# A change to a kernel

A Trainium2 kernel in raw Bass. Each change is traced through the code before it is run; then its result is given, and at the end why.

## The inputs

The reference program's inputs, by name, type and shape:

~~~text
x: float32 [2, 1024, 256]
ctx_512: float32 [2, 64, 128]
g_xattn: float32 [2]
g_ffn: float32 [2]
L0_xattn_ln1_g: float32 [256]
L0_xattn_ln1_b: float32 [256]
L0_xattn_ln2_g: float32 [256]
L0_xattn_ln2_b: float32 [256]
L0_xattn_a1_wq: float32 [16, 256, 32]
L0_xattn_a1_wk: float32 [16, 256, 32]
L0_xattn_a1_wv: float32 [16, 256, 32]
L0_xattn_a1_li1_w: float32 [512, 256]
L0_xattn_a1_li1_b: float32 [256]
L0_xattn_a1_lnx_g: float32 [256]
L0_xattn_a1_lnx_b: float32 [256]
L0_xattn_a1_lny_g: float32 [256]
L0_xattn_a1_lny_b: float32 [256]
L0_xattn_a1_ln3_g: float32 [256]
L0_xattn_a1_ln3_b: float32 [256]
L0_xattn_a1_li2_w: float32 [256, 1024]
L0_xattn_a1_li2_b: float32 [1024]
L0_xattn_a1_li3_w: float32 [1024, 256]
L0_xattn_a1_li3_b: float32 [256]
L0_xattn_a2_wq: float32 [16, 256, 32]
L0_xattn_a2_wk: float32 [16, 128, 32]
L0_xattn_a2_wv: float32 [16, 128, 32]
L0_xattn_a2_li1_w: float32 [512, 256]
L0_xattn_a2_li1_b: float32 [256]
L0_xattn_a2_lnx_g: float32 [256]
L0_xattn_a2_lnx_b: float32 [256]
L0_xattn_a2_lny_g: float32 [128]
L0_xattn_a2_lny_b: float32 [128]
L0_xattn_a2_ln3_g: float32 [256]
L0_xattn_a2_ln3_b: float32 [256]
L0_xattn_a2_li2_w: float32 [256, 1024]
L0_xattn_a2_li2_b: float32 [1024]
L0_xattn_a2_li3_w: float32 [1024, 256]
L0_xattn_a2_li3_b: float32 [256]
L0_ffn_wqkv: float32 [2, 256, 1536]
L0_ffn_q_scale: float32 [2, 64]
L0_ffn_k_scale: float32 [2, 64]
L0_ffn_wo: float32 [2, 512, 256]
L0_ffn_ln_g: float32 [2, 256]
L0_ffn_ln_b: float32 [2, 256]
L0_ffn_w1: float32 [2, 256, 1364]
L0_ffn_b1: float32 [2, 1364]
L0_ffn_w2: float32 [2, 682, 256]
L0_ffn_b2: float32 [2, 256]
L1_xattn_Wq: float32 [256, 256]
L1_xattn_bq: float32 [256]
L1_xattn_Wk: float32 [128, 256]
L1_xattn_bk: float32 [256]
L1_xattn_Wv: float32 [128, 256]
L1_xattn_bv: float32 [256]
L1_xattn_Wo: float32 [256, 256]
L1_xattn_bo: float32 [256]
L1_ffn_norm_weight: float32 [256]
L1_ffn_router_weight: float32 [16, 256]
L1_ffn_router_bias: float32 [16]
L1_ffn_fc1_weight: float32 [16, 1024, 256]
L1_ffn_fc1_bias: float32 [16, 1024]
L1_ffn_fc2_weight: float32 [16, 256, 1024]
L1_ffn_fc2_bias: float32 [16, 256]
~~~

## The kernel

This version passes the check below. Parts that the changes do not touch are left out, as marked.

~~~python
def build(nc, io, out):
    import concourse.bass as bass
    from concourse import mybir
    from collections import namedtuple
    from contextlib import ExitStack
    F32, F16, BF16, U32, I32 = mybir.dt.float32, mybir.dt.float16, mybir.dt.bfloat16, mybir.dt.uint32, mybir.dt.int32
    ALU = mybir.AluOpType
    ACT = mybir.ActivationFunctionType
    X = mybir.AxisListType.X
    P = 128
    B, N, D = io["x"].shape
    TOK = B * N
    NT = TOK // P
    TPB = N // P
    J = 4
    G = NT // J
    GW = J * P
    KD = D // P
    EPS = 1e-5
    def signals(phase, names):
        sems = []
        for n in names.split():
            sems.append(nc.alloc_semaphore(f"{phase}_{n.lstrip('@')}"))
            if not n.startswith("@"):
                nc.gpsimd.sem_inc(sems[-1], 1)
        nc.all_engine_barrier()
        return namedtuple("Signals", names.replace("@", ""))(*sems)
# ... lines 28 to 30 left out
    def sb(name, shape, dt=F32, where=None):
        return (where or stack).enter_context(nc.sbuf_tensor(name, shape, dt))
# ... lines 33 to 38 left out
    with stack:
        xres = sb("xres", [P, NT, D])
        x0res = sb("x0res", [P, NT, D])
        ident = sb("ident", [P, P])
        eps = sb("eps", [P, 2])
        power = sb("power", [P, 2 * J])
# ... lines 45 to 132 left out
        with ExitStack() as c:
# ... lines 134 to 159 left out
            with nc.Block() as block:
# ... lines 161 to 297 left out
                def _(act):
                    def root_x(g):
# ... lines 300 to 302 left out
                        act.activation(sd1[:], mo1[:, :, 1], ACT.Sqrt, bias=eps[:, 1:2], scale=1.0 + EPS).then_inc(s.root1, 1)
# ... lines 304 to 308 left out
                    def affine(g):
# ... lines 310 to 312 left out
                        for k in range(KD):
                            act.activation(xTs[g % 2][:, k, :], zps[k][:], ACT.Identity, bias=aff[:, 1, k:k + 1],
                                           scale=aff[:, 0, k:k + 1]).then_inc(s.affine_done, 1)
                        for k in range(KD):
                            act.activation(yTs[g % 2][:, k, :], zps[k][:], ACT.Identity, bias=aff[:, 3, k:k + 1],
                                           scale=aff[:, 2, k:k + 1]).then_inc(s.affine_done, 1)
                    def high_part(g, n):
# ... lines 320 to 323 left out
                        act.activation(parts[:, t, 0, m, :], pps[n % 6][:], ACT.Copy,
                                       scale=SCALE1 if t == 0 else 1.0).then_inc(s.hi_done, 1)
# ... lines 326 to 351 left out
                def _(pe):
                    def turn(g):
                        pe.wait_ge(s.h_done, g * J + J)
# ... lines 355 to 358 left out
                        for k in range(KD):
                            for j in range(J):
                                mm = pe.transpose(zps[k][:, j * P:(j + 1) * P], h[:, j, k * P:(k + 1) * P], ident[:])
                        mm.then_inc(s.zT_done, 1)
                    def project(g, n):
                        pe.wait_ge(s.affine_done, g * 4 + (2 if n < 4 else 4))
                        last = g * 12 + n - 6
                        if last >= 0:
                            if last % 12 < 8:
                                pe.wait_ge(s.lo_done, last // 12 * 8 + last % 12 + 1)
                            else:
                                pe.wait_ge(s.v_done, last // 12 * 4 + last % 12 - 7)
                        if g == 0 and n % 4 == 0:
                            pe.wait_ge((s.wq_in, s.wk_in, s.wv_in)[n // 4], 16)
                        for k in range(KD):
                            if n < 4:
                                mm = pe.matmul(pps[n % 6][:], wq[:, k, n * P:(n + 1) * P], xTs[g % 2][:, k, :],
                                               start=(k == 0), stop=(k == KD - 1))
                            elif n < 8:
                                mm = pe.matmul(pps[n % 6][:], wk[:, k, (n - 4) * P:(n - 3) * P], yTs[g % 2][:, k, :],
                                               start=(k == 0), stop=(k == KD - 1))
                            else:
                                mm = pe.matmul(pps[n % 6][:], yTs[g % 2][:, k, (n - 8) * P:(n - 7) * P], wv[:, k, :],
                                               start=(k == 0), stop=(k == KD - 1))
                        mm.then_inc(s.proj_done, 1)
                    turn(0)
                    for g in range(G):
                        for n in range(12):
                            project(g, n)
# ... lines 388 to 390 left out
        with ExitStack() as c:
            QUAD = 4
            QUADS = B * H1 // QUAD
            UNITS = QUADS * TPB * QUAD
            prob = sb("prob", [P, 3, N], F32, c)
            probT = sb("probT", [P, 6, N], F32, c)
            after = sb("after", [P, P], F32, c)
            negmax = sb("negmax", [P, 4], F32, c)
            rowsum = sb("rowsum", [P, 2, QUAD], F32, c)
            rinv = sb("rinv", [P, 2, QUAD], F32, c)
            rwide = sb("rwide", [P, 2, QUAD, D1], F32, c)
            rT = sb("rT", [P, 2, P], F32, c)
            slots = [ps(f"sps{i}", [P, N], c) for i in range(4)]
            def place(n):
                return n // (QUAD * TPB), n // QUAD % TPB, n % QUAD
            def blocks(n):
                return TPB - place(n)[1]
            def evac_parts(n):
                j, total = place(n)[2], blocks(n)
                if total <= 4:
                    return [("act" if j % 2 else "dve", 0, total)]
                low, high = ("dve", "act") if total == TPB else ("act", "dve")
                return [(low, 0, 4), (high, 4, total)]
            def evacuated(who, n):
                return sum(part[0] == who for m in range(n + 1) for part in evac_parts(m))
            def home(tile):
                nxt = tile * QUAD + QUAD
                return 0 if nxt < UNITS and blocks(nxt) <= 4 else QUAD - 1
            s = signals("a1a", "@cleared @after_ready @scores @max_done @exp_done @masked "
                        "@turned @evac_act @evac_dve @rinv_done @widened @r_turned @rT_done @pv_done @out_done @next_in")
            with nc.Block() as block:
                @block.sync
                def _(sp):
                    load_quad(sp, 1)
                    next_count = t1_ahead(sp, s.next_in) + x2_ahead(sp, s.next_in)
                    for quad in range(2, QUADS):
                        sp.wait_ge(s.scores, QUAD * TPB * (quad - 1))
# ... lines 428 to 430 left out
                def _(pe):
                    def score(n):
                        quad, i, j = place(n)
                        buf = quad % 2 * QUAD + j
                        if i == 0:
                            pe.wait_ge(landed[buf], 128 * (quad // 2 + 1))
                        for half in range(2):
                            if n >= 4:
                                for who, lo, _ in evac_parts(n - 4):
                                    if lo // 4 == half:
                                        pe.wait_ge(s.evac_act if who == "act" else s.evac_dve, evacuated(who, n - 4))
                            if half == 1 and j == QUAD - 1 and n > QUAD and home(n // QUAD - 1) == QUAD - 1:
                                pe.wait_ge(s.out_done, n // QUAD)
                            if half == 1 and j == 0 and n > QUAD and home(n // QUAD - 2) == 0:
                                pe.wait_ge(s.out_done, n // QUAD - 1)
                            mm = pe.matmul(slots[n % 4][:, half * 512:(half + 1) * 512], qs[:, buf, i * P:(i + 1) * P],
                                           ks[:, buf, half * 512:(half + 1) * 512], start=True, stop=True)
                        mm.then_inc(s.scores, 1)
                    def turn(n):
                        i, total = place(n)[1], blocks(n)
                        pe.wait_ge(s.exp_done, n + 1)
                        for at in range(total):
                            t = i + 1 + at if at < total - 1 else i
                            mm = pe.transpose(slots[n % 4][:, at * P:(at + 1) * P], prob[:, n % 3, t * P:(t + 1) * P], ident[:])
                        mm.then_inc(s.turned, 1)
                    def weigh(tile):
                        last = tile * QUAD + QUAD - 1
                        quad, i, _ = place(last)
                        total = blocks(last)
                        acc = slots[home(tile)]
# ... lines 461 to 466 stand in the diff
                                pe.wait_ge(s.masked, last + 1)
                            for j in range(QUAD):
                                mm = pe.matmul(acc[j * D1:(j + 1) * D1, 512:512 + P], vres[:, quad * QUAD + j, t, :],
# ... lines 470 to 478 stand in the diff
                        turn(n)
                        if n % QUAD == 0 and n > 0:
                            weigh(n // QUAD - 1)
                        if n + 3 < UNITS:
                            score(n + 3)
                    weigh(UNITS // QUAD - 1)
                @block.vector
                def _(dve):
                    def row_max(n):
                        dve.wait_ge(s.scores, n + 1)
                        if n >= 4:
                            dve.wait_ge(s.exp_done, n - 3)
                        dve.tensor_reduce(negmax[:, n % 4:n % 4 + 1], slots[n % 4][:], X, ALU.max, negate=True).then_inc(s.max_done, 1)
                    def evacuate(n):
                        for who, lo, hi in evac_parts(n):
                            if who == "dve":
                                dve.wait_ge(s.turned, n + 1)
                                if n >= 6:
                                    dve.wait_ge(s.pv_done, (n - 6) // QUAD + 1)
                                dve.tensor_copy(probT[:, n % 6, lo * P:hi * P], slots[n % 4][:, lo * P:hi * P]).then_inc(s.evac_dve, 1)
                    def inverse(tile):
                        dve.wait_ge(s.exp_done, tile * QUAD + QUAD)
                        if tile >= 2:
                            dve.wait_ge(s.widened, tile - 1)
                        dve.reciprocal(rinv[:, tile % 2, :], rowsum[:, tile % 2, :]).then_inc(s.rinv_done, 1)
                    def output(tile):
                        quad, i, _ = place(tile * QUAD)
                        dve.wait_ge(s.pv_done, tile + 1)
                        dve.wait_ge(s.rT_done, tile + 1)
                        dve.tensor_tensor(ores[:, quad, i * P:(i + 1) * P], slots[home(tile)][:, 512:512 + P], rT[:, tile % 2, :],
# ... lines 509 to 511 left out
                    for n in range(UNITS):
                        if n + 2 < UNITS:
                            row_max(n + 2)
                        if n % QUAD == QUAD - 1:
                            inverse(n // QUAD)
                        evacuate(n)
                        if n % QUAD == 0 and n > 0:
                            output(n // QUAD - 1)
                    output(UNITS // QUAD - 1)
                @block.scalar
                def _(act):
                    def exponent(n):
                        tile = n // QUAD
                        act.wait_ge(s.max_done, n + 1)
                        if n >= 3:
                            act.wait_ge(s.turned, n - 2)
                        if n % QUAD == 0 and tile >= 2:
                            act.wait_ge(s.rinv_done, tile - 1)
                        act.activation(prob[:, n % 3, :], slots[n % 4][:], ACT.Exp, bias=negmax[:, n % 4:n % 4 + 1],
                                       accum_out=rowsum[:, tile % 2, n % QUAD:n % QUAD + 1]).then_inc(s.exp_done, 1)
                    def evacuate(n):
                        for who, lo, hi in evac_parts(n):
                            if who == "act":
                                act.wait_ge(s.turned, n + 1)
                                if n >= 6:
                                    act.wait_ge(s.pv_done, (n - 6) // QUAD + 1)
                                act.copy(probT[:, n % 6, lo * P:hi * P], slots[n % 4][:, lo * P:hi * P]).then_inc(s.evac_act, 1)
                    def inverses(tile):
                        act.wait_ge(s.r_turned, tile + 1)
                        if tile >= 2:
                            act.wait_ge(s.out_done, tile - 1)
                        act.copy(rT[:, tile % 2, :], slots[home(tile)][:, 512 + P:512 + 2 * P]).then_inc(s.rT_done, 1)
                    exponent(0)
                    for n in range(UNITS):
                        if n + 1 < UNITS:
                            exponent(n + 1)
                        evacuate(n)
                        if n % QUAD == 0 and n > 0:
                            inverses(n // QUAD - 1)
                    inverses(UNITS // QUAD - 1)
                @block.gpsimd
                def _(pool):
# ... lines 554 to 558 left out
                    for n in range(UNITS):
                        tile, total = n // QUAD, blocks(n)
                        if n % QUAD == QUAD - 1:
                            pool.wait_ge(s.rinv_done, tile + 1)
                            if tile >= 2:
                                pool.wait_ge(s.r_turned, tile - 1)
                            pool.tensor_copy(rwide[:, tile % 2, :, :],
                                             rinv[:, tile % 2, :].unsqueeze(2).to_broadcast([P, QUAD, D1])).then_inc(s.widened, 1)
                        who = evac_parts(n)[-1][0]
                        pool.wait_ge(s.evac_act if who == "act" else s.evac_dve, evacuated(who, n))
# ... lines 569 to 574 left out
        def attention_tail(phase, weights, out_T, finish):
# ... lines 576 to 578 left out
            with ExitStack() as c:
# ... lines 580 to 583 left out
                zT = sb(phase + "zT", [P, KD, GW], F32, c)
                hT = sb(phase + "hT", [P, FC, GW], F32, c)
# ... lines 586 to 590 left out
                var = sb(phase + "var", [P, 2, J], F32, c)
                rs1 = sb(phase + "rs1", [P, J], F32, c)
                rs2 = sb(phase + "rs2", [P, J], F32, c)
                tps = [ps(f"{phase}tps{i}", [P, GW], c) for i in range(4)]
                p1 = [ps(f"{phase}p1{i}", [P, 2, D], c) for i in range(2)]
                p3 = [ps(f"{phase}p3{i}", [P, 2, D], c) for i in range(2)]
                s = signals(phase, "@base_done @p1_done @x1_done @stats1 @moments1 @var1 @rstd1 @z_done @z_turned @zT_done "
                            "@h_done @gelu_done @sum1 @sum2 @p3_done @y_done @gated @stats2 @moments2 @var2 @rstd2 @scaled @x_out")
                with nc.Block() as block:
                    @block.gpsimd
                    def _(pool):
                        def base(g):
                            if g > 0:
                                pool.wait_ge(s.x1_done, g * 2)
                            for j in range(J):
                                pool.tensor_tensor(xb[:, j, :], x0res[:, g * J + j, :], b1[:], ALU.add).then_inc(s.base_done, 1)
                        def inverse1(g):
                            pool.wait_ge(s.moments1, g * J + J)
                            pool.tensor_scalar(var[:, 0, :], mom1[:, :, 1], EPS, None, ALU.add).then_inc(s.var1, 1)
# ... lines 610 to 612 left out
                            pool.tensor_tensor(rs1[:], var[:, 0, :], power[:, 0:J], ALU.pow).then_inc(s.rstd1, 1)
# ... lines 614 to 622 left out
                        def inverse2(g, q):
                            two = slice(2 * q, 2 * q + 2)
                            pool.wait_ge(s.moments2, g * J + 2 * q + 2)
                            pool.tensor_scalar(var[:, 1, two], mom2[:, two, 1], EPS, None, ALU.add).then_inc(s.var2, 1)
# ... lines 627 to 629 left out
                            pool.tensor_tensor(rs2[:, two], var[:, 1, two], power[:, 0:2], ALU.pow).then_inc(s.rstd2, 1)
# ... lines 631 to 644 left out
                    def _(dve):
                        def hidden_input(g):
                            dve.wait_ge(s.base_done, g * J + J)
# ... lines 648 to 650 left out
                            for q in range(2):
                                dve.wait_ge(s.p1_done, g * J + 2 * q + 2)
# ... lines 653 to 657 left out
                            for j in range(J):
                                dve.wait_ge(s.stats1, g * J + j + 1)
                                dve.bn_aggr(mom1[:, j, :], stat1[:, j, :]).then_inc(s.moments1, 1)
                            dve.wait_ge(s.rstd1, g + 1)
# ... lines 662 to 666 left out
                        def result(g):
# ... lines 668 to 670 left out
                            for q in range(2):
# ... lines 672 to 676 left out
                                if finish == "gate":
                                    for j in two:
                                        t = g * J + j
                                        dve.scalar_tensor_tensor(out=xres[:, t, :], in0=y[:, j, :], scalar=gate[:, 0:1],
                                                                 in1=xres[:, t, :], op0=ALU.mult, op1=ALU.add).then_inc(s.gated, 1)
                                for j in two:
                                    if finish == "gate":
                                        dve.wait_ge(s.gated, g * J + j + 1)
                                        dve.bn_stats(stat2[:, j, :], xres[:, g * J + j, :]).then_inc(s.stats2, 1)
# ... lines 686 to 712 left out
                    def _(act):
                        for g in range(G):
                            if g > 0:
                                act.wait_ge(s.h_done, g * FC)
                            for k in range(KD):
                                act.wait_ge(s.z_turned, g * KD + k + 1)
                                act.activation(zT[:, k, :], tps[k][:], ACT.Identity, bias=aff[:, 1, k:k + 1],
                                               scale=aff[:, 0, k:k + 1]).then_inc(s.zT_done, 1)
# ... lines 721 to 776 left out
        def cross_attention(phase, H, DK, src, res, weights, affine, biases, scale, ahead):
# ... lines 778 to 786 left out
            with ExitStack() as c:
# ... lines 788 to 806 left out
                xT = sb(phase + "xT", [P, 2, KD, GW], F32, c)
# ... lines 808 to 818 left out
                tps = ps(phase + "t_ps", [P, 512], c)
# ... lines 820 to 834 left out
                with nc.Block() as block:
# ... lines 836 to 839 left out
                    def _(pool):
# ... lines 841 to 875 left out
                        def share(t):
# ... lines 877 to 962 left out
                    def _(act):
                        def y_out():
                            act.wait_ge(s.y_turned, 1)
                            if affine:
                                act.activation(yT[:], sps[0][:, 0:P], ACT.Identity, bias=yaff[:, 1:2],
                                               scale=yaff[:, 0:1]).then_inc(s.yT_done, 1)
# ... lines 969 to 983 left out
                        def exponent(t):
                            act.wait_ge(s.prob_ready, t + 1)
                            act.activation(prob[:, t % NPB, :], prob[:, t % NPB, :], ACT.Exp, scale=scale).then_inc(s.exp_done, 1)
# ... lines 987 to 1030 left out
                    def _(pe):
# ... lines 1032 to 1060 left out
                        def project(n):
                            g, m = n // J, n % J
                            pe.wait_ge(s.xT_done, J * g + J)
                            if chunk(n) > 0:
                                pe.wait_ge(s.qT_done, chunk(n))
                            for k in range(KD):
                                mm = pe.matmul(qps[:], wq[:, k, m * P:(m + 1) * P], xT[:, g % 2, k, :],
                                               start=(k == 0), stop=(k == KD - 1))
                            mm.then_inc(s.q_done, 1)
# ... lines 1070 to 1128 left out
        def local_attention(l, ahead):
# ... lines 1130 to 1134 left out
            with ExitStack() as c:
# ... lines 1136 to 1176 left out
                with nc.Block() as block:
# ... lines 1178 to 1187 left out
                    def _(pool):
# ... lines 1189 to 1209 left out
                        def scale(t):
# ... lines 1211 to 1505 left out
        def gated_ffn(l, weights):
# ... lines 1507 to 1510 left out
            with ExitStack() as c:
                pair = sb(ph + "pair", [P, J, 2, 6], F32, c)
                mom = sb(ph + "mom", [P, J, 2], F32, c)
                var = sb(ph + "var", [P, J], F32, c)
# ... lines 1515 to 1520 left out
                tps = [ps(f"{ph}t{i}", [P, GW], c) for i in range(2)]
# ... lines 1522 to 1526 left out
                with nc.Block() as block:
# ... lines 1528 to 1545 left out
                    def _(dve):
# ... lines 1547 to 1566 left out
                        def gated_product(g, f):
# ... lines 1568 to 1571 left out
                            dve.scalar_tensor_tensor(out=hT[0:n, f, :], in0=pa[f % 2][0:n, :], scalar=b1[0:n, 0, f:f + 1],
                                                     in1=gl[0:n, f % 2, :], op0=ALU.add, op1=ALU.mult).then_inc(s.h_done, 1)
                        def residual(g):
                            dve.wait_ge(s.base_done, g * J + J)
                            for q in range(2):
                                t = g * J + 2 * q
                                dve.wait_ge(s.p3_done, g * J + 2 * q + 2)
                                dve.tensor_tensor(x0res[:, t:t + 2, :], p3[q][:], xb[:, 2 * q:2 * q + 2, :], ALU.add).then_inc(s.x_done, 1)
                            if l == DEPTH - 1:
                                dve.wait_ge(s.x_done, g * 2 + 2)
                                for t in range(g * J, g * J + J):
                                    dve.scalar_tensor_tensor(out=xres[:, t, :], in0=x0res[:, t, :], scalar=gate[:, 2:3],
                                                             in1=xres[:, t, :], op0=ALU.mult, op1=ALU.add).then_inc(s.gated, 1)
# ... lines 1585 to 1595 left out
                    def _(act):
                        for g in range(G):
                            if g > 0:
                                act.wait_ge(s.ag_done, g * NF)
                            for k in range(KD):
                                act.wait_ge(s.z_turned, g * KD + k + 1)
                                act.activation(zT[:, k, :], tps[k][:], ACT.Identity, bias=aff[:, 1, k:k + 1],
                                               scale=aff[:, 0, k:k + 1]).then_inc(s.zT_done, 1)
                            for f, (f0, n) in enumerate(FCH):
                                act.wait_ge(s.ag_done, g * NF + f + 1)
                                if g * NF + f >= 2:
                                    act.wait_ge(s.h_done, g * NF + f - 1)
                                act.activation(gl[0:n, f % 2, :], pg[f % 2][0:n, :], ACT.Gelu, bias=b1[0:n, 1, f:f + 1]).then_inc(s.gelu_done, 1)
                    @block.tensor
                    def _(pe):
                        def late(g):
                            if g > 0:
                                pe.wait_ge(s.zT_done, g * KD)
                            for j in range(J):
# ... lines 1615 to 1617 left out
                                if inner:
                                    mm = pe.matmul(tps[0][:, j * P:(j + 1) * P], carry[:], x0res[:, t - 1, HALF:D], start=False, stop=True)
                            mm.then_inc(s.late_done, 1)
                        def turn(g):
                            pe.wait_ge(s.z_done, g * J + J)
                            for k in range(KD):
                                for j in range(J):
                                    mm = pe.transpose(tps[k][:, j * P:(j + 1) * P], z[:, j, k * P:(k + 1) * P], ident[:])
                                mm.then_inc(s.z_turned, 1)
                        def hidden(g, f):
                            f0, n = FCH[f]
                            if g * NF + f >= 2:
                                pe.wait_ge(s.h_done, g * NF + f - 1)
# ... lines 1631 to 1635 left out
                        def project(g, j):
                            if g > 0 and j % 2 == 0:
                                pe.wait_ge(s.x_done, g * 2 - 1 + j // 2)
                            for f, (f0, n) in enumerate(FCH):
                                if j == 0:
                                    pe.wait_ge(s.h_done, g * NF + f + 1)
                                mm = pe.matmul(p3[j // 2][:, j % 2, :], hT[0:n, f, j * P:(j + 1) * P], w2[0:n, f, :],
                                               start=(f == 0), stop=(f == NF - 1))
                            mm.then_inc(s.p3_done, 1)
                        late(0)
                        turn(0)
                        for g in range(G):
# ... lines 1648 to 1652 left out
                            for j in range(J):
                                project(g, j)
# ... lines 1655 to 1661 left out
        shift = sb("shift", [P, P], F32, x3_ctx)
# ... lines 1663 to 1675 left out
        E = io["L1_ffn_router_bias"].shape[0]
# ... lines 1677 to 1679 left out
        SEG = P // E
        SEGW = TOK // SEG
        rw = sb("r_rw", [P, KD, 2, 2 * E], F32, attn)
        rb = sb("r_rb", [P, 1], F32, attn)
        pick = sb("r_pick", [P, 3 * P + E + 1], F32, attn)
        def router_ahead(sp, sem):
# ... lines 1686 to 1688 left out
            sp.dma_start(rw[:], io["router_wT"].rearrange("(k p) h n -> p k h n", p=P)).then_inc(sem, 16)
# ... lines 1690 to 1692 left out
        cross_attention("x3", H3, D3, lambda t: xres[:, t, :], ores, x3_weights, False, biases3, D3 ** -0.5, router_ahead)
        FE = io["L1_ffn_fc1_bias"].shape[1]
        CAP = max(1, -(-TOK // E))
        ROW = D + E
        AROW = D + 1
        assert CAP == P
        token_rows = nc.dram_tensor("token_rows", (TOK, ROW), F32).ap()
# ... lines 1700 to 1704 left out
        w2e = sb("w2e", [P, RING, FE // P, D], F32, moe)
        b1e = sb("b1e", [P, E, FE // P], F32, moe)
        b2e = sb("b2e", [P, E, D], F32, moe)
# ... lines 1708 to 1722 stand in the diff
            rden = sb("r_rden", [P, J], F32, c)
            zero = sb("r_zero", [P, AROW], F32, c)
            logits = sb("logits", [P, SEGW], F32, c)
# ... lines 1726 to 1748 left out
            moved = sb("k_moved", [P, CAP], F32, c)
            tps = [ps(f"r_t{i}", [P, GW], c) for i in range(2)]
            p1 = [ps(f"r_p{i}", [P, 2, D], c) for i in range(4)]
# ... lines 1752 to 1759 stand in the diff
                        "@bits_done @rest_done @used_done @laned @moved_done @dealt @idx_done")
            with nc.Block() as block:
                @block.sync
                def _(sp):
                    sp.wait_ge(s.zeroed, 1)
                    sp.dma_start(mixed.rearrange("(t p) c -> p t c", p=P),
                                 zero[:].unsqueeze(1).to_broadcast([P, NT, AROW])).then_inc(s.mixed_zero, 16)
                    for r in range(RING):
                        sp.dma_start(w1e[:, r, :, :], io["fc1_T"][r].rearrange("(k p) f -> p k f", p=P)).then_inc(s.next_in, 16)
                        sp.dma_start(w2e[:, r, :, :], io["fc2_T"][r].rearrange("(k p) c -> p k c", p=P)).then_inc(s.next_in, 16)
# ... lines 1770 to 1776 stand in the diff
                                 io["L1_ffn_fc2_bias"].rearrange("e c -> (e c)").unsqueeze(0).to_broadcast([P, E * D])).then_inc(s.next_in, 16)
                    sp.wait_ge(s.rows_out, 16 * G)
                    sp.wait_ge(s.mixed_zero, 16)
                    sp.wait_ge(s.next_in, 32 + 32 * RING)
                @block.gpsimd
                def _(pool):
                    def base(g):
                        for j in range(J):
# ... lines 1785 to 1805 stand in the diff
                    for i in range(2):
                        pool.memset(lane[i][:, 0:CAP // 2], 0.0).then_inc(s.zeroed, 1)
                    base(1)
# ... lines 1809 to 1813 left out
                def _(dve):
                    def advance(g):
                        for j in range(J):
                            t = g * J + j
                            dve.wait_ge(s.p1_done, g * J + j // 2 * 2 + 2)
                            dve.wait_ge(s.base_done, t + 1)
                            dve.scalar_tensor_tensor(out=xres[:, t, :], in0=p1[g % 2 * 2 + j // 2][:, j % 2, :], scalar=gate[:, 1:2],
                                                     in1=xres[:, t, :], op0=ALU.mult, op1=ALU.add).then_inc(s.x_done, 1)
# ... lines 1822 to 1837 stand in the diff
                        dve.tensor_reduce(top[:], plg[:], X, ALU.max, negate=True).then_inc(s.top_done, 1)
                        dve.wait_ge(s.top_done, g + 1)
                        if g > 0:
                            dve.wait_ge(s.probs_done, g)
                        dve.tensor_tensor(ex[:], plg[:], top[:].unsqueeze(2).to_broadcast([P, J, E]), ALU.add).then_inc(s.shifted, 1)
                    def share_out(g):
                        dve.wait_ge(s.exp_done, g + 1)
                        dve.tensor_reduce(den[:], ex[:], X, ALU.add).then_inc(s.den_done, 1)
# ... lines 1846 to 1868 stand in the diff
                        dve.max(best[:, e8], logits[:]).then_inc(s.best_done, 1)
# ... lines 1870 to 1875 stand in the diff
                        v = ap.rearrange("p (n t d) -> p n t d", t=2, d=d)
                        return v[:, :, 0, :], v[:, :, 1, :]
                    def merge(level, src, n):
# ... lines 1879 to 1944 left out
                    dve.wait_ge(s.zeroed, 3)
# ... lines 1946 to 1963 left out
                    dve.wait_ge(s.dealt, 1)
                    dve.tensor_copy(idxT[:], plg[:].rearrange("p a e -> p (a e)")[:, 0:E]).then_inc(s.idx_done, 1)
                @block.scalar
# ... lines 1967 to 1984 stand in the diff
                        act.activation(logits[q, :], plt[q, :], ACT.Identity, bias=rb[q, 0:1]).then_inc(s.lgT_out, 1)
# ... lines 1986 to 1998 stand in the diff
                        if g >= 2:
                            pe.wait_ge(s.x_done, (g - 1) * J)
                        for j in range(J):
                            t = g * J + j
                            at = t % TPB * P
                            for k in range(KD):
                                mm = pe.matmul(p1[g % 2 * 2 + j // 2][:, j % 2, :], ores[:, t // TPB * MC3 + k, at:at + P], wo[:, k, :],
                                               start=(k == 0), stop=(k == KD - 1))
                            mm.then_inc(s.p1_done, 1)
                    def turn_rows(g):
                        pe.wait_ge(s.row_done, g * J + J)
                        if g > 0:
# ... lines 2011 to 2017 stand in the diff
                        if g > 0:
# ... lines 2019 to 2025 stand in the diff
                        pe.wait_ge(s.lgT_out, g + 1)
                        if g > 0:
                            pe.wait_ge(s.shifted, g)
                        q = slice(32 * g, 32 * g + 32)
                        for j in range(SEGW // P):
                            mm = pe.transpose(plg[:, 2 * j:2 * j + 2, :], logits[q, j * P:(j + 1) * P], ident[q, q])
# ... lines 2032 to 2043 stand in the diff
                    pe.matmul(p1[0][:, 0, 2:3], pick[:, P:2 * P], cnt[:, 0:1], start=True, stop=True).then_inc(s.summed, 1)
                    pe.wait_ge(s.laned, 8)
# ... lines 2046 to 2049 left out
        with ExitStack() as c:
            FC = FE // P
            xe = sb("xe", [P, E, ROW], F32, c)
# ... lines 2053 to 2058 left out
            s = signals("e", "@w_in0 @w_in1 @w_in2 @w_in3 @turned @xT_done @fc1_done @gelu_done "
# ... lines 2060 to 2062 left out
            with nc.Block() as block:
# ... lines 2064 to 2083 left out
                def _(dve):
                    def tokens(e):
# ... lines 2086 to 2088 left out
                        dve.tensor_copy(xeT[:, e % 2, :], bx[e % 2][:]).then_inc(s.xT_done, 1)
# ... lines 2090 to 2115 left out
                def _(pe):
                    def turn(e):
                        pe.wait_ge(x_in[e], 16)
                        if e >= 2:
                            pe.wait_ge(s.xT_done, e - 1)
                        for k in range(KD):
                            mm = pe.transpose(bx[e % 2][:, k * P:(k + 1) * P], xe[:, e, k * P:(k + 1) * P], ident[:])
                        mm.then_inc(s.turned, 1)
                    def fc1(e):
                        if e >= RING:
                            pe.wait_ge(w_in[e % RING], 32 * (e // RING))
                        pe.wait_ge(s.xT_done, e + 1)
# ... lines 2128 to 2153 left out
        with ExitStack() as c:
            acc = sb("acc", [P, NT, AROW], F32, c)
            none = sb("none", [P, NT], F32, c)
            coef = sb("coef", [P, NT], F32, c)
# ... lines 2158 to 2160 left out
            with nc.Block() as block:
                @block.sync
                def _(sp):
# ... lines 2164 to 2166 left out
                    for g in range(G):
                        sp.wait_ge(s.x_done, 1 + g * J + J)
# ... lines 2169 to 2172 left out
                def _(dve):
                    for g in range(G):
# ... lines 2175 to 2181 left out
                        dve.reciprocal(coef[:, t], none[:, t]).then_inc(s.inverse_done, 1)
                        dve.wait_ge(s.inverse_done, 1 + g + 1)
                        dve.tensor_scalar(coef[:, t], coef[:, t], gate[:, 3:4], None, ALU.mult).then_inc(s.coef_done, 1)
                        dve.wait_ge(s.coef_done, 1 + g + 1)
# ... lines 2186 to 2193 left out
def shape_constants(tokens=1024, dim=64, window=128):
    import numpy as np
    half = np.arange(0, dim, 2, dtype=np.float32)
# ... lines 2197 to 2200 left out
    power = (t - tokens // 2) / np.float32(window // 2)
    scale = (base[None, :] ** power[:, None]).astype(np.float32)
# ... lines 2203 to 2213 left out
    before = same & (seg[:, None] < seg[None, :])
# ... lines 2215 to 2246 left out
~~~

## The check

Each version is built for the chip and then run in the instruction-level simulator with its race detector on. The run must end, and the outputs must be finite and agree with the reference within bounds. A version can fail by a data race, a semaphore race, a deadlock, NaN or inf, wrong values, a read of memory that it has not written, or a refusal by the build. The simulator fills memory that was never written with NaN and refuses most reads of bytes that still belong to an earlier tile. The race detector takes semaphore waits and drains, with what follows from them, as order. Queue order serves between TensorE's matmuls and transposes, except in the row-tile case below; on another engine it does not order a compute instruction's write after an earlier compute instruction's read, whatever the distance. It also counts as data races, when nothing orders them, two engines on one PSUM bank and 32-partition quadrant, reads included; two matmuls from different row tiles of one tiling mode into one bank and quadrant; and two Pool instructions in which different Q7 cores both read or both write the same 16 partitions, the cores being counted from each operand's start partition. A wait on an engine's compute instruction covers its earlier compute instructions. Most reads of SBUF or PSUM bytes last written under another tensor's name are refused, padding included.

## Change 1, to the kernel above

~~~diff
--- before.py
+++ after.py
@@ -461,6 +461,9 @@
                         for who, sem in (("act", s.evac_act), ("dve", s.evac_dve)):
                             if evacuated(who, last):
                                 pe.wait_ge(sem, evacuated(who, last))
+                        pe.wait_ge(s.widened, tile + 1)
+                        pe.transpose(acc[:, 512 + P:512 + 2 * P], rwide[:, tile % 2, :, :].rearrange("p h d -> p (h d)"),
+                                     ident[:]).then_inc(s.r_turned, 1)
                         for at in range(total):
                             t = i + 1 + at if at < total - 1 else i
                             if t == i:
@@ -470,9 +473,6 @@
                                                probT[:, (tile * QUAD + j) % 6, at * P:(at + 1) * P],
                                                start=(at == 0), stop=(at == total - 1))
                         mm.then_inc(s.pv_done, 1)
-                        pe.wait_ge(s.widened, tile + 1)
-                        pe.transpose(acc[:, 512 + P:512 + 2 * P], rwide[:, tile % 2, :, :].rearrange("p h d -> p (h d)"),
-                                     ident[:]).then_inc(s.r_turned, 1)
                     for n in range(3):
                         score(n)
                     for n in range(UNITS):
@@ -1708,15 +1708,12 @@
         with ExitStack() as c:
             gbo = sb("r_gbo", [P, D], F32, c)
             stat = sb("r_stat", [P, J, 6], F32, c)
-            mom = sb("r_mom", [P, 2, J, 2], F32, c)
-            var = sb("r_var", [P, J], F32, c)
-            share = sb("r_share", [P, J], F32, c)
-            rstd1 = sb("r_rstd", [P, J], F32, c)
-            rrms = sb("r_rr", [P, J], F32, c)
-            coef = sb("r_coef", [P, 2, J], F32, c)
+            mom = sb("r_mom", [P, G, J, 2], F32, c)
+            var = sb("r_var", [P, G, J], F32, c)
+            coef = sb("r_coef", [P, G, J], F32, c)
             h = sb("r_h", [P, 2, J, D], F32, c)
-            row = sb("r_row", [P, 2, J, ROW], F32, c)
-            xT = sb("r_xT", [P, KD, GW], F32, c)
+            row = sb("r_row", [P, G, J, ROW], F32, c)
+            xT = sb("r_xT", [P, 2, KD, GW], F32, c)
             top = sb("r_top", [P, J], F32, c)
             ex = sb("r_ex", [P, J, E], F32, c)
             den = sb("r_den", [P, J], F32, c)
@@ -1752,8 +1749,8 @@
             plg = ps("r_lgps", [P, J, E], c)
             plt = ps("r_ltps", [P, SEGW], c)
             sums = p1[0][:, 0, 0:3]
-            s = signals("r", "@zeroed @mixed_zero @gbo_done @base_done @p1_done @x_done @stats @moments @var_done @rstd_done @ratio1 @ratio2 "
-                        "@ratio_eps @rrms_done @coef_done @h_done @row_done @row_turned @xT_done @lgT_done @lgT_out @lg_turned "
+            s = signals("r", "@zeroed @mixed_zero @gbo_done @base_done @p1_done @x_done @stats @moments @var_done "
+                        "@coef_done @h_done @row_done @row_turned @xT_done @lgT_done @lgT_out @lg_turned "
                         "@top_done @shifted @exp_done @den_done @rden_done @probs_done @rows_out "
                         "@next_in @best_done @found @removed @reversed @merged @sorted @in_blocks @met @low_done @low_turned @least0 @spread "
                         "@over_done @counted @placed @summed @room_done @ahead_done @eq_done @first_done @left_done @take_done @mine_done "
@@ -1770,7 +1767,7 @@
                     for g in range(G):
                         sp.wait_ge(s.probs_done, g + 1)
                         sp.dma_start(token_rows.rearrange("(t p) c -> p t c", p=P)[:, g * J:(g + 1) * J, :],
-                                     row[:, g % 2, :, :]).then_inc(s.rows_out, 16)
+                                     row[:, g, :, :]).then_inc(s.rows_out, 16)
                     with nc.allow_non_contiguous_dma(reason="biases by channel"):
                         sp.dma_start(b1e[:], io["L1_ffn_fc1_bias"].rearrange("e (k p) -> p e k", p=P)).then_inc(s.next_in, 16)
                     sp.dma_start(b2e[:].rearrange("p e c -> p (e c)"),
@@ -1785,21 +1782,9 @@
                             pool.tensor_tensor(xres[:, g * J + j, :], xres[:, g * J + j, :], gbo[:], ALU.add).then_inc(s.base_done, 1)
                     def coefficients(g):
                         pool.wait_ge(s.moments, g * J + J)
-                        pool.tensor_scalar(var[:], mom[:, g % 2, :, 1], EPS, None, ALU.add).then_inc(s.var_done, 1)
+                        pool.tensor_scalar(var[:, g, :], mom[:, g, :, 1], 1.0 + EPS, EPS * EPS, ALU.mult, ALU.add).then_inc(s.var_done, 1)
                         pool.wait_ge(s.var_done, g + 1)
-                        pool.tensor_tensor(rstd1[:], var[:], power[:, 0:J], ALU.pow).then_inc(s.rstd_done, 1)
-                        pool.wait_ge(s.rstd_done, g + 1)
-                        pool.tensor_tensor(share[:], mom[:, g % 2, :, 1], rstd1[:], ALU.mult).then_inc(s.ratio1, 1)
-                        pool.wait_ge(s.ratio1, g + 1)
-                        pool.tensor_tensor(share[:], share[:], rstd1[:], ALU.mult).then_inc(s.ratio2, 1)
-                        pool.wait_ge(s.ratio2, g + 1)
-                        pool.tensor_scalar(share[:], share[:], EPS, None, ALU.add).then_inc(s.ratio_eps, 1)
-                        pool.wait_ge(s.ratio_eps, g + 1)
-                        pool.tensor_tensor(rrms[:], share[:], power[:, 0:J], ALU.pow).then_inc(s.rrms_done, 1)
-                        pool.wait_ge(s.rrms_done, g + 1)
-                        if g >= 2:
-                            pool.wait_ge(s.row_done, (g - 1) * J)
-                        pool.tensor_tensor(coef[:, g % 2, :], rstd1[:], rrms[:], ALU.mult).then_inc(s.coef_done, 1)
+                        pool.tensor_tensor(coef[:, g, :], var[:, g, :], power[:, 0:J], ALU.pow).then_inc(s.coef_done, 1)
                     pool.wait_ge(s.gbo_done, 1)
                     base(0)
                     pool.memset(zero[:], 0.0).then_inc(s.zeroed, 1)
@@ -1822,16 +1807,14 @@
                         for j in range(J):
                             dve.wait_ge(s.x_done, g * J + j + 1)
                             dve.bn_stats(stat[:, j, :], xres[:, g * J + j, :]).then_inc(s.stats, 1)
-                        if g >= 2:
-                            dve.wait_ge(s.coef_done, g - 1)
                         for j in range(J):
                             dve.wait_ge(s.stats, g * J + j + 1)
-                            dve.bn_aggr(mom[:, g % 2, j, :], stat[:, j, :]).then_inc(s.moments, 1)
+                            dve.bn_aggr(mom[:, g, j, :], stat[:, j, :]).then_inc(s.moments, 1)
                         if g >= 2:
                             dve.wait_ge(s.row_done, (g - 1) * J)
                         for j in range(J):
                             dve.wait_ge(s.moments, g * J + j + 1)
-                            dve.scalar_tensor_tensor(out=h[:, g % 2, j, :], in0=xres[:, g * J + j, :], scalar=mom[:, g % 2, j, 0:1],
+                            dve.scalar_tensor_tensor(out=h[:, g % 2, j, :], in0=xres[:, g * J + j, :], scalar=mom[:, g, j, 0:1],
                                                      in1=nw[:], op0=ALU.subtract, op1=ALU.mult).then_inc(s.h_done, 1)
                     def shift(g):
                         dve.wait_ge(s.lg_turned, g + 1)
@@ -1846,23 +1829,27 @@
                         dve.wait_ge(s.den_done, g + 1)
                         dve.reciprocal(rden[:], den[:]).then_inc(s.rden_done, 1)
                         dve.wait_ge(s.rden_done, g + 1)
-                        if g >= 2:
-                            dve.wait_ge(s.rows_out, (g - 1) * 16)
                         dve.wait_ge(s.row_done, g * J + J)
-                        dve.tensor_tensor(row[:, g % 2, :, D:ROW].rearrange("p (h q) e -> p q h e", h=2),
+                        dve.tensor_tensor(row[:, g, :, D:ROW].rearrange("p (h q) e -> p q h e", h=2),
                                           ex[:].rearrange("p (q h) e -> p q h e", h=2),
                                           rden[:].rearrange("p (q h) -> p q h", h=2).unsqueeze(3).to_broadcast([P, 2, 2, E]),
                                           ALU.mult).then_inc(s.probs_done, 1)
                     dve.tensor_scalar(gbo[:], bo[:], gate[:, 1:2], None, ALU.mult).then_inc(s.gbo_done, 1)
                     advance(0)
                     advance(1)
-                    for g in range(G):
+                    advance(2)
+                    shift(0)
+                    advance(3)
+                    share_out(0)
+                    for g in range(1, G - 1):
                         shift(g)
-                        if g + 2 < G:
-                            advance(g + 2)
                         share_out(g)
                     dve.wait_ge(s.lgT_out, G)
                     for r in range(CAP // 8):
+                        if r == 1:
+                            shift(G - 1)
+                        if r == 3:
+                            share_out(G - 1)
                         e8 = slice(r * 8, r * 8 + 8)
                         if r > 0:
                             dve.wait_ge(s.removed, r)
@@ -1870,6 +1857,8 @@
                         dve.wait_ge(s.best_done, r + 1)
                         dve.max_index(where8[:, e8], best[:, e8], logits[:]).then_inc(s.found, 1)
                         dve.wait_ge(s.found, r + 1)
+                        if r == 0:
+                            dve.wait_ge(s.lg_turned, G)
                         if r + 1 < CAP // 8:
                             dve.match_replace(logits[:], best[:, e8], logits[:], -3.4028235e38).then_inc(s.removed, 1)
                     def halves(ap, d):
@@ -1967,18 +1956,16 @@
                 def _(act):
                     def rows_ready(g):
                         act.wait_ge(s.coef_done, g + 1)
-                        if g >= 2:
-                            act.wait_ge(s.rows_out, (g - 1) * 16)
                         for j in range(J):
                             act.wait_ge(s.h_done, g * J + j + 1)
-                            act.activation(row[:, g % 2, j, 0:D], h[:, g % 2, j, :], ACT.Copy,
-                                           scale=coef[:, g % 2, j:j + 1]).then_inc(s.row_done, 1)
+                            act.activation(row[:, g, j, 0:D], h[:, g % 2, j, :], ACT.Copy,
+                                           scale=coef[:, g, j:j + 1]).then_inc(s.row_done, 1)
                     def turned_rows(g):
-                        if g > 0:
-                            act.wait_ge(s.lgT_done, g)
+                        if g >= 2:
+                            act.wait_ge(s.lgT_done, g - 1)
                         for k in range(KD):
                             act.wait_ge(s.row_turned, g * KD + k + 1)
-                            act.copy(xT[:, k, :], tps[k][:]).then_inc(s.xT_done, 1)
+                            act.copy(xT[:, g % 2, k, :], tps[k][:]).then_inc(s.xT_done, 1)
                     def biased(g):
                         act.wait_ge(s.lgT_done, g + 1)
                         q = slice(32 * g, 32 * g + 32)
@@ -1986,13 +1973,15 @@
                     def exponent(g):
                         act.wait_ge(s.shifted, g + 1)
                         act.activation(ex[:], ex[:], ACT.Exp).then_inc(s.exp_done, 1)
+                    rows_ready(0)
+                    turned_rows(0)
                     for g in range(G):
-                        rows_ready(g)
-                        if g > 0:
-                            exponent(g - 1)
-                        turned_rows(g)
+                        if g + 1 < G:
+                            rows_ready(g + 1)
                         biased(g)
-                    exponent(G - 1)
+                        if g + 1 < G:
+                            turned_rows(g + 1)
+                        exponent(g)
                 @block.tensor
                 def _(pe):
                     def project(g):
@@ -2011,7 +2000,7 @@
                             pe.wait_ge(s.xT_done, g * KD)
                         for k in range(KD):
                             for j in range(J):
-                                mm = pe.transpose(tps[k][:, j * P:(j + 1) * P], row[:, g % 2, j, k * P:(k + 1) * P], ident[:])
+                                mm = pe.transpose(tps[k][:, j * P:(j + 1) * P], row[:, g, j, k * P:(k + 1) * P], ident[:])
                             mm.then_inc(s.row_turned, 1)
                     def route(g):
                         pe.wait_ge(s.xT_done, g * KD + KD)
@@ -2019,7 +2008,7 @@
                             pe.wait_ge(s.lgT_out, g)
                         for k in range(KD):
                             for h in range(2):
-                                mm = pe.matmul(plt[32 * g:32 * g + 32, :], rw[:, k, h, :], xT[:, k, h * SEGW:(h + 1) * SEGW],
+                                mm = pe.matmul(plt[32 * g:32 * g + 32, :], rw[:, k, h, :], xT[:, g % 2, k, h * SEGW:(h + 1) * SEGW],
                                                start=(k == 0 and h == 0), stop=(k == KD - 1 and h == 1))
                         mm.then_inc(s.lgT_done, 1)
                     def turn_logits(g):
@@ -2032,12 +2021,15 @@
                         mm.then_inc(s.lg_turned, 1)
                     project(0)
                     project(1)
+                    project(2)
+                    turn_rows(0)
                     for g in range(G):
-                        turn_rows(g)
                         route(g)
+                        if g == 0:
+                            project(3)
+                        if g + 1 < G:
+                            turn_rows(g + 1)
                         turn_logits(g)
-                        if g + 2 < G:
-                            project(g + 2)
                     pe.wait_ge(s.counted, 1)
                     pe.wait_ge(s.x_done, G * J)
                     pe.matmul(p1[0][:, 0, 0:2], pick[:, 0:P], cnt[:], start=True, stop=True)
~~~

### Trace

1. The hunks, in order.
- `weigh`: the `widened` wait and the transpose of `rwide` into `acc[:, 512 + P:512 + 2 * P]`, incrementing `r_turned`, move from after the weighted matmuls to before them.
- Router allocations: `mom`, `var`, `coef` and `row` get G copies. `xT` gets two. `share`, `rstd1` and `rrms` go.
- Signals: `rstd_done`, `ratio1`, `ratio2`, `ratio_eps` and `rrms_done` go.
- SP: the row store reads `row[:, g]`.
- Pool: the coefficient chain becomes two instructions.
- Vector `advance`: the `coef_done` wait goes and `mom` is indexed by g.
- Vector `share_out`: the `rows_out` wait goes.
- Vector order: four `advance` calls are interleaved, `shift(G-1)` and `share_out(G-1)` enter the selection loop, and an `lg_turned` wait comes before the first `match_replace`.
- Scalar: the `rows_out` wait goes, `xT` is double-buffered and the loop is reordered.
- TensorE: `row` and `xT` indices change, and the project/turn order changes.

2. Hunk 1, bank geometry. A slot is `[P, N]` fp32, and the two score matmuls of 512 columns fill two 2 KiB banks. The weighted sum goes to `acc[j * D1:(j + 1) * D1, 512:512 + P]`, columns 512 to 639. The transpose goes to columns 640 to 767. Both lie in the second bank. The four heads cover all four quadrants (`[P, QUAD, D1]` flattens to P, so D1 = 32), and the transpose also covers 128 partitions.

3. Does the transpose now disturb accumulation? It precedes every `start=(at == 0)` matmul of the tile, and each head owns its quadrant. The later starts clear written bits but not data, as the Trainium skill's PSUM page states. The transposed values at 640 to 767 survive and the sums are right.

4. Can the earlier `widened` wait block? Pool's copy for tile t stands at n = 4t+3, before Pool's remaining work for that unit. It needs `rinv_done` t+1, hence `exp_done` 4t+4. TensorE issued `score(4t+3)` at iteration 4t, and `weigh(t)` comes after `turn(4t+4)`. For the last tile, 4t+3 is the last unit and its score is also long issued. Pool's `r_turned >= tile - 1` is met by two tiles earlier. No cycle appears.

5. Who reads that bank after `r_turned`? Scalar's `inverses(tile)` does: `act.wait_ge(s.r_turned, tile + 1)`, then `act.copy(rT[...], slots[home(tile)][:, 512 + P:512 + 2 * P])`. Before the change, `r_turned` came from an instruction behind all weighted matmuls, so the wait covered them. Now it comes from one in front of them. Does another Scalar wait cover them?

6. Tile 0 by hand. TensorE at n=4 does `turn(4)`, then `weigh(0)`: wait `widened` 1, transpose giving `r_turned` 1, then the matmuls for `at` = 0 to 7 and j = 0 to 3, giving `pv_done` 1, then `score(7)`. Scalar at n=4 does `exponent(5)`, whose `max_done` 6 needs `scores` 6, issued at n=2. `evacuate(4)` waits `turned` 5, which precedes `weigh(0)`, and has no `pv_done` wait because n < 6. `inverses(0)` then waits `r_turned` 1 only. The copy may run while the matmuls write the same bank and quadrants.

7. A middle tile and the last. For tile t, Scalar at n = 4t+4 has at most `pv_done >= (4t-2)//4 + 1 = t`, which covers tile t-1 and not t. `exponent(4t+5)` needs `scores` 4t+6, issued before `weigh(t)`. `out_done >= tile - 1` concerns tile t-2. The last tile runs `inverses(UNITS // QUAD - 1)` behind `r_turned` alone. In the other direction, TensorE's matmuls in `weigh` wait on `masked` only, for a score-side product of Pool, and no `rT_done` wait stands between transpose and matmuls. Neither side is ordered.

8. Do disjoint columns excuse it? The PSUM page says a TensorE write and a ScalarE read on one bank and quadrant collide whatever the columns. The check counts two engines there as a data race. Vector's `output` waits both `pv_done` and `rT_done`, so it is safe, but the Scalar copy is not.

9. Router formula. Formerly coef = (v+e)^-1/2 · (v/(v+e)+e)^-1/2, which is (v + e(v+e))^-1/2. The new `1.0 + EPS` multiply and `EPS * EPS` add give v(1+e)+e², the same. Both are SBUF operands on Pool, with `var_done` g+1 between them.

10. Removed waits. `mom`, `coef` and `row` are written once per g, so the `coef_done`, `row_done` and `rows_out` reuse waits guard nothing now. `h` still has two slots and keeps `row_done` (g-1)·J. `xT[g % 2]` was read by `route(g-2)`, covered by `lgT_done` g-1.

11. Order in the router, G = 4 (four logit quadrants). TensorE runs project 0, 1, 2, `turn_rows(0)`, `route(0)`, `project(3)` with `x_done` 8, `turn_rows(1)` with `row_done` 8, `turn_logits(0)`. Scalar supplies rows 0 and 1 from `h_done` 8 and then `biased(0)`. Vector has finished `advance(2)`, so `shift(0)` gets `lg_turned` 1. `advance(3)` needs `row_done` 8 and `p1_done` 16, both reachable. In the middle, `turn_logits(1)` needs `shifted` 1, given. Last, `turn_logits(3)` needs `shifted` 3, given before the selection loop, and `lg_turned` 4 then opens both the r=0 `match_replace` and `shift(3)` at r=1. Scalar's `exponent(3)` follows, and `share_out(3)` stands at r=3. No deadlock.

12. `logits` is overwritten by `match_replace` only after `lg_turned` G, which covers the transposes reading it. The space growth is a few KiB for `row` and `xT`. The total cannot be formed from the printed lines.

13. Weighing: the router hunks trace clean. The Scalar read of the accumulator bank against TensorE's weighted matmuls is unordered for every tile and comes in an earlier phase. Values could look right in a given simulation, yet the detector should report the bank conflict. The forecast is a data race in the first attention phase.

Verdict before the run: it fails with a data race (chance of passing: 4 in 100).

### Result

The version failed with a data race.

~~~text
PsumBankConflict: PSUM bank conflict (core 0): Activation READ(sps3) and the earlier PE WRITE(sps3) both use PSUM bank 7, partitions 0-31, and nothing orders them: the earlier instruction is PE instruction #191 and engine Activation is only synchronized with PE instructions through #182.
Prior Instruction I-1270 :  PE Matmult out=[dt.float32@sps3_set+512:[[1024, 32], [1, 128]]] in=[dt.float32@probT_set+256:[[6144, 128], [1, 128]], dt.float32@vres_set+96:[[8192, 128], [1, 32]]] start_tensor_calc=False stop_tensor_calc=False tile_size=(128, 32) tile_position=(0, 0) 
Current Instruction I-6802 : ACT TensorCopy wait:S[a1a_r_turned]>=1 out=[dt.float32@rT_set:[[256, 128], [1, 128]]] in=[dt.float32@sps3_set+640:[[1024, 128], [1, 128]]]  update:S[a1a_rT_done]++1
~~~

## Trying a fix

Steps 5 to 7 found it: Activation's sps3+640 copy waits only `a1a_r_turned` >= 1, reaching PE #182, the moved transpose; #191, tile 0's weighted matmul at sps3+512 (`at` 2, head 0), follows, also in bank 7, partitions 0-31. The copy must wait for all weighted matmuls.

~~~diff
--- before.py
+++ after.py
@@ -539,4 +539,5 @@
                     def inverses(tile):
                         act.wait_ge(s.r_turned, tile + 1)
+                        act.wait_ge(s.pv_done, tile + 1)
                         if tile >= 2:
                             act.wait_ge(s.out_done, tile - 1)
~~~

`pv_done` at `tile + 1` is raised by the tile's last weighted matmul, so Scalar's copy follows every write to the bank. The transpose stays in front. No cycle appears: before the change `r_turned` came after those same matmuls, so Scalar waited equally late. The build has already accepted the space. The remaining risk is a router ordering fault hidden behind this first message, though its printed waits trace clean. Chance of passing: 88 in 100.

The patched version passed the check.

The run confirms that `pv_done` closes the conflict, though it was not run on a chip. The patch cures it, keeping the moved transpose but putting Scalar's copy behind the weighted matmuls again, as it stood before the change. The older `r_turned` wait is now redundant there. A `rT_done` wait in `weigh`, between transpose and matmuls, is another place, untested. No run tested the router hunks alone.

## Why change 1 failed

In the kernel before the change the transpose stood last, so Scalar's `r_turned` wait also covered the weighted matmuls. The rule, from the check and the Trainium skill's PSUM page, is that two engines may not use one bank and quadrant unordered, even at different columns.

The fault is real on a chip: by the skill, an overlap in time raises `PSUM_COLLISION` (status 1004) and colliding readers mostly get wrong data. Not run.

The trace in hindsight. Steps 5 to 8 decided it.

Two steps are false in detail. Step 7's "behind `r_turned` alone" omits `act.wait_ge(s.out_done, tile - 1)`; that wait reaches only tile - 2, so the finding stands. Its "wait on `masked` only" omits the `evac_act`, `evac_dve` and `widened` waits at the head of `weigh`; none of them is raised after this tile's copy. Step 12's "a few KiB" is too small: with KD = 2, D = 256 and E = 16, `row` grows by 8,704 bytes and `xT` by 4,096, together 12,800 per partition.

Step 7's "score-side product of Pool" for `masked` and step 9's power of -1/2 rest on left-out lines. The patched version keeps the router change and passes, so the check found no fault in the router code that steps 9 to 12 trace. The trace named no second fault, and the run showed none.

To carry over. When an instruction that raises a semaphore is moved ahead of others in its queue, list what the semaphore used to cover, and check that each waiter's accesses are still ordered against the instructions now behind it, in PSUM by bank and quadrant, not by column.
